# A change to a kernel

A Trainium2 kernel in raw Bass. Each change is traced through the code before it is run; then its result is given, and at the end why.

## The inputs

From the reference program:

~~~python
kernel_name = 'mk_cond_resid_d4_seqx_r8_0f8b9c'
~~~

The reference program's inputs, by name, type and shape:

~~~text
x: float32 [8, 128, 512]
itok_B_0_23: int32 [8]
itok_B_0_15: int32 [8]
itok_B_3_7: int32 [8]
itok_Bx16_0_63: int32 [8, 16]
itok_B_207_1644: int32 [8]
L0_cond_W: float32 [512, 512]
L0_cond_b: float32 [512]
L0_cond_lora_As: float32 [32, 512, 16]
L0_cond_lora_Bs: float32 [32, 16, 512]
L1_cond_weight: float32 [16, 512, 512]
L2_cond_A: float32 [8, 512, 16]
L2_cond_B: float32 [8, 16, 512]
L3_cond_Wq: float32 [4096, 512]
L3_cond_Wk: float32 [1024, 512]
L3_cond_Wv: float32 [1024, 512]
L3_cond_Wo: float32 [512, 4096]
L3_cond_q_norm_w: float32 [128]
L3_cond_k_norm_w: float32 [128]
L3_cond_k_cache: float32 [64, 32, 8, 128]
L3_cond_v_cache: float32 [64, 32, 8, 128]
~~~

## The kernel

This version passes the check below. Parts that the changes do not touch are left out, as marked.

~~~python
from contextlib import ExitStack
import numpy as np
import concourse.bass as bass
from concourse import mybir
ALU = mybir.AluOpType
ACT = mybir.ActivationFunctionType
F32 = mybir.dt.float32
F32R = mybir.dt.float32r
I32 = mybir.dt.int32
P = 128
B = 8
HID = 512
KT = HID // P
RANK = 16
SLOTS0, SLOTS1, SLOTS2 = 32, 16, 8
HQ, HK, D = 32, 8, 128
GROUP = HQ // HK
PAGES, PSIZE, NPP = 64, 32, 16
CACHE = NPP * PSIZE
CCH = CACHE // P
CH = CCH + 1
KEYS = CACHE + P
ROWS_PER_PAGE = PSIZE // CCH
UNITS = HK * B
WQKV = GROUP * D + 2 * D
WCOLS = KT * WQKV + GROUP * HID
WCH = WCOLS // B
AHEAD = B + 1
BLOCK = 32
NB = P // BLOCK
THETA = 10000.0
EPS = 1e-06
SCALE = 1.0 / float(np.sqrt(D))
LORA_SCALE = 2.0
NEG = -1e30
TWO_PI = 2.0 * np.pi
TURN_A = 6.28125
TURN_B = float(np.float32(np.round((TWO_PI - TURN_A) * 2.0**21) / 2.0**21))
TURN_C = float(TWO_PI - TURN_A - TURN_B)
ROUND_MAGIC = 1.5 * 2.0**23
PI_BELOW = float(np.nextafter(np.float32(np.pi), np.float32(0.0)))
def build(nc, x, x_t, ids0, ids1, ids2, table, lens, w0_t, bias0, lora_a, lora_b, w1_t, w2_b, w2_a,
          w_qkvo, q_norm, k_norm, k_rows, v_rows, inv_freq, row_in_table, ident_in, out):
    ctx = ExitStack()
    with ctx:
        def sem(name):
            return ctx.enter_context(nc.semaphore(name))
        def sb(name, shape, dt=F32, scope=ctx):
            return scope.enter_context(nc.sbuf_tensor(name, shape, dt))
        def pb(name, shape, scope=ctx):
            return scope.enter_context(nc.psum_tensor(name, shape, F32))
        w_hi = sb("w_hi", [P, 2, WCOLS], F32R)
        w_lo = sb("w_lo", [P, 2, WCOLS], F32R)
        w_raw = sb("w_raw", [P, 2, WCH])
# ... lines 55 to 59 left out
        ident = sb("ident", [P, P])
# ... lines 61 to 65 left out
        k_raw = sb("k_raw", [P, CCH * D])
# ... lines 67 to 69 left out
        xt_dram = nc.dram_tensor("xt_split", [B, P, 2, HID], F32).ap()
        w_raw_in = sem("w_raw_in")
        w_split = sem("w_split")
        w_rounded = sem("w_rounded")
# ... lines 74 to 76 left out
        def w_home(chunk):
            return ((chunk >> 3) & 1) * WCOLS + (chunk & 7) * WCH
        w_hi_flat = w_hi[:, :, :].rearrange("p s c -> p (s c)")
        w_lo_flat = w_lo[:, :, :].rearrange("p s c -> p (s c)")
        def weight_high(copy, chunk, raw):
            return copy(w_hi_flat[:, bass.ds(w_home(chunk), WCH)], raw)
        def weight_low(chunk, raw):
            hi = w_hi_flat[:, bass.ds(w_home(chunk), WCH)]
            lo = w_lo_flat[:, bass.ds(w_home(chunk), WCH)]
            return nc.gpsimd.tensor_tensor(lo, raw, hi.bitcast(F32), ALU.subtract)
        with ExitStack() as p1:
            def slot(s):
                return s % 2
# ... lines 90 to 136 left out
            def psem(name):
                return ctx.enter_context(nc.semaphore(name))
# ... lines 139 to 153 left out
            def one(t, at):
                return t[bass.ds(at, 1)].rearrange("a p k r -> p (a k) r") if len(t.shape) == 4 else t[bass.ds(at, 1)].rearrange("a p c -> (a p) c")
        with ExitStack() as p2:
            rot_a = sb("rot_a", [P, GROUP + 1, D], scope=p2)
            rot_b = sb("rot_b", [P, GROUP + 1, D], scope=p2)
            rot = sb("rot", [P, GROUP + 1, D], scope=p2)
            key_sum = sb("key_sum", [P, D], scope=p2)
# ... lines 161 to 165 left out
            kt_hi = sb("kt_hi", [P, 2 * KEYS], F32R, scope=p2)
            kt_lo = sb("kt_lo", [P, 2 * KEYS], F32R, scope=p2)
# ... lines 168 to 170 left out
            v_new = sb("v_new", [P, D], scope=p2)
            prob = sb("prob", [P, GROUP, KEYS], scope=p2)
            blocks = sb("blocks", [P, NB, CH, GROUP, BLOCK], scope=p2)
            prob_t = sb("prob_t", [P, NB, CH, GROUP, BLOCK], scope=p2)
            ot_hi = sb("ot_hi", [P, GROUP * P], F32R, scope=p2)
            ot_lo = sb("ot_lo", [P, GROUP * P], F32R, scope=p2)
            mask = sb("mask", [P, KEYS], scope=p2)
            low = sb("low", [P, GROUP], scope=p2)
            total = sb("total", [P, GROUP], scope=p2)
            inv = sb("inv", [P, GROUP], scope=p2)
# ... lines 181 to 187 left out
            def psem(name):
                return ctx.enter_context(nc.semaphore(name))
# ... lines 190 to 199 left out
            blocks_turned = psem("blocks_turned")
            pt_in = [psem(f"pt_in_{j}") for j in range(NB)]
            pv_done, ot_hi_out, ot_lo_out = psem("pv_done"), psem("ot_hi_out"), psem("ot_lo_out")
            out_proj, y_added, out_in = psem("out_proj"), psem("y_added"), psem("out_in")
            MIDDLE = KEYS - (512 - P)
            CUTS = ((KEYS - MIDDLE, KEYS), (0, KEYS - MIDDLE)), ((0, MIDDLE), (MIDDLE, KEYS))
            def keys_of(kt, u, lo, hi):
                return kt[:, bass.ds((u & 1) * KEYS + lo, hi - lo)]
            PAIR = 2 * P
            def next_value(u):
                return v_next[:, bass.ds((u & 1) * D, D)]
            def score_slot(h):
                return P + (h % 2) * KEYS
            with nc.Block() as block:
                @block.sync
                def _(sp):
# ... lines 216 to 273 left out
                    def next_input(u):
                        sp.wait_ge(kv_proj, u)
                        sp.nop(nofuse=True)
                        sp.dma_start(x_s[:, :, :].bitcast(F32), xt_dram[bass.ds(u & 7, 1), :, :, :].rearrange("a p s c -> p (a s) c")).then_inc(x_s_in, 16)
                    def place_blocks(n, first=False):
                        sp.wait_ge(blocks_turned, GROUP * (n + 1))
                        sp.nop(nofuse=True)
                        if not first:
                            sp.wait_ge(pv_done, 2 * n)
                        sp.nop(nofuse=True)
                        for a in range(NB):
                            for j in range(NB):
                                sp.dma_start(prob_t[j * BLOCK:(j + 1) * BLOCK, a, :, :, :].rearrange("p c h q -> p (c h q)"),
                                             blocks[a * BLOCK:(a + 1) * BLOCK, j, :, :, :].rearrange("p c h q -> p (c h q)")).then_inc(pt_in[j], 16)
                    def store_out(u):
                        sp.wait_ge(y_added, u + 1)
                        sp.nop(nofuse=True)
                        sp.dma_start(out[bass.ds(u & 7, 1), :, :].rearrange("a p c -> p (a c)"),
                                     y[:, bass.ds(u & 7, 1), :].rearrange("p a c -> p (a c)")).then_inc(out_in, 16)
                    def step(n, inputs, weights, finished, first=False):
                        if inputs:
                            next_input(n + 2)
                        if weights:
                            sp.wait_ge(w_split, n + AHEAD)
                            sp.nop(nofuse=True)
                            sp.dma_start(w_raw[:, 0, :], w_qkvo[bass.ds(n + AHEAD, 1), :, :].rearrange("a p c -> p (a c)")).then_inc(w_raw_in, 16)
                        place_blocks(n, first)
                        if finished:
                            store_out(n - 2)
                    sp.wait_ge(xt_stored, 32)
                    next_input(1)
                    sp.wait_ge(xt_stored, 16 * B)
                    step(0, True, True, False, first=True)
                    with sp.Fori(1, UNITS - AHEAD) as n:
                        step(n, True, True, False)
                    with sp.Fori(UNITS - AHEAD, UNITS - B + 2) as n:
                        step(n, True, False, False)
                    with sp.Fori(UNITS - B + 2, UNITS - 2) as n:
                        step(n, True, False, True)
# ... lines 313 to 318 left out
                def _(pool):
                    steps = [0]
                    def step(ins):
                        steps[0] += 1
                        ins.then_inc(pool_step, 1)
                        pool.wait_ge(pool_step, steps[0])
# ... lines 325 to 391 left out
                    def next_keys(u):
                        pool.wait_ge(kc_turned, u)
                        gather(u, k_row, k_row_set, k_raw, k_rows, k_in)
                    def next_values(u):
                        pool.wait_ge(pv_done, 2 * u)
                        gather(u, v_row, v_row_set, v_raw, v_rows, v_in)
                    def sum_queries(u, first=False):
                        pool.wait_ge(q_rotated, u + 1)
                        if not first:
                            pool.wait_ge(rot_turned, u)
                        nc.gpsimd.tensor_tensor(rot[:, 0:GROUP, :], rot_a[:, 0:GROUP, :], rot_b[:, 0:GROUP, :], ALU.add).then_inc(q_summed, 1)
                    def norm_factors(u):
                        pool.wait_ge(var_done, u + 1)
                        nc.gpsimd.tensor_tensor(rstd[:, :], var[:, :], neg_half[:, :], ALU.pow).then_inc(rstd_done, 1)
                    def move_new_value(u, values):
                        pool.wait_ge(vn_out, u + 1)
                        if values:
                            pool.wait_ge(pv_done, 2 * u)
                        pool.nop(nofuse=True)
                        nc.gpsimd.tensor_copy(v_new[:, :], next_value(u)).then_inc(vn_moved, 1)
                    def step(n, weights, keys, values, last):
                        if weights:
                            pool.wait_ge(w_rounded, n + AHEAD + 1)
                            weight_low(n + AHEAD, w_raw[:, 0, :]).then_inc(w_split, 1)
                        if not last:
                            sum_queries(n + 1)
                            norm_factors(n + 1)
                        if keys:
                            next_keys(n + 2)
                        move_new_value(n, values)
                        if values:
                            next_values(n)
                    sum_queries(0, first=True)
                    norm_factors(0)
                    next_keys(1)
                    step(0, True, True, False, False)
                    with pool.Fori(1, UNITS - AHEAD) as n:
                        step(n, True, True, True, False)
                    with pool.Fori(UNITS - AHEAD, UNITS - 2) as n:
                        step(n, False, True, True, False)
                    step(UNITS - 2, False, False, True, False)
                    step(UNITS - 1, False, False, True, True)
                @block.scalar
                def _(act):
                    def copy(dst, src):
                        return nc.scalar.activation(dst, src, ACT.Copy)
# ... lines 438 to 453 left out
                    def second_turned(e, first=False):
                        act.wait_ge(t2_done, e + 1)
                        if not first:
                            act.wait_ge(h2_done, e)
                        copy(x2t[:, :], ps_t2[:, :]).then_inc(t2_out, 1)
# ... lines 459 to 463 left out
                    def third_turned(e, first=False):
                        act.wait_ge(t3_done, e + 1)
                        if not first:
                            act.wait_ge(xt_stored, 16 * e)
                        copy(x3t[:, 0, :], ps_t3[:, :]).then_inc(t3_hi, 1)
                    def store(e):
                        act.wait_ge(t3_lo, e + 1)
                        act.dma_start(one(xt_dram, e), x3t[:, :, :].bitcast(F32)).then_inc(xt_stored, 16)
# ... lines 472 to 504 left out
                    def copy(dst, src):
                        return nc.scalar.activation(dst, src, ACT.Copy)
                    def square(src, h):
                        nc.scalar.activation(junk[:, h, :], src, ACT.Square, accum_out=sq[:, h:h + 1]).then_inc(sq_done, 1)
                    def query_squares(u, heads, first=False):
                        act.wait_ge(q_rotated, u + 1)
                        if not first:
                            act.wait_ge(var_done, u)
                        for h in heads:
                            square(ps_q[:, h * D:(h + 1) * D], h)
                    def key_squares(u):
                        act.wait_ge(kv_proj, u + 1)
                        square(ps_kv[:, 0:D], GROUP)
                    def scale_key(u):
                        act.wait_ge(key_summed, u + 1)
                        act.wait_ge(rstd_done, u + 1)
                        nc.scalar.activation(rot[:, GROUP, :], key_sum[:, :], ACT.Copy, scale=rstd[:, GROUP:GROUP + 1]).then_inc(key_scaled, 1)
                    def cached_high(u, first=False):
                        act.wait_ge(kc_turned, u + 1)
                        if not first:
                            act.wait_ge(scores, GROUP * (u - 1))
                        copy(keys_of(kt_hi, u, 0, CACHE), ps_x[:, :]).then_inc(kc_hi_out, 1)
                    def rotated_high(u):
                        act.wait_ge(rot_turned, u + 1)
                        copy(qt_hi[:, :], ps_q[:, :])
                        copy(keys_of(kt_hi, u, CACHE, KEYS), ps_kv[:, 2 * D:3 * D]).then_inc(qt_hi_out, 1)
                    def out_high(u, pair, first=False):
                        act.wait_ge(pv_done, 2 * u + pair + 1)
                        if not first:
                            act.wait_ge(out_proj, u)
                        copy(ot_hi[:, pair * PAIR:(pair + 1) * PAIR], ps_o[pair][:, 0:PAIR]).then_inc(ot_hi_out, 1)
                    def new_value(u, first=False):
                        if not first:
                            act.wait_ge(vn_moved, u - 1)
                        copy(next_value(u), ps_kv[:, D:2 * D]).then_inc(vn_out, 1)
                    def exps(n, h):
                        act.wait_ge(low_done, GROUP * n + h + 1)
                        nc.scalar.activation(prob[:, h, :], prob[:, h, :], ACT.Exp, bias=low[:, h:h + 1], scale=-1.0,
                                             accum_out=total[:, h:h + 1]).then_inc(exp_done, 1)
                    def normalize(n, h):
                        act.wait_ge(inv_done, GROUP * n + h + 1)
                        nc.scalar.activation(prob[:, h, :], prob[:, h, :], ACT.Copy, scale=inv[:, h:h + 1]).then_inc(prob_done, 1)
                    def step(n, last, first=False, second=False):
                        exps(n, 0)
                        exps(n, 1)
                        normalize(n, 0)
                        normalize(n, 1)
                        if not last:
                            query_squares(n + 1, range(GROUP))
                            key_squares(n + 1)
                            new_value(n + 1, first=first)
                            cached_high(n + 1, first=first)
                        exps(n, 2)
                        if not first:
                            out_high(n - 1, 0, first=second)
                        exps(n, 3)
                        if not last:
                            scale_key(n + 1)
                        normalize(n, 2)
                        if not first:
                            out_high(n - 1, 1, first=second)
                        if not last:
                            rotated_high(n + 1)
                        normalize(n, 3)
                    store(B - 2)
                    second_turned(B - 1)
                    query_squares(0, range(GROUP), first=True)
                    key_squares(0)
                    new_value(0, first=True)
                    second_low_rank(B - 1)
                    cached_high(0, first=True)
                    scale_key(0)
                    rotated_high(0)
                    third_turned(B - 1)
                    store(B - 1)
                    step(0, False, first=True)
                    step(1, False, second=True)
                    with act.Fori(2, UNITS - 1) as n:
                        step(n, False)
                    step(UNITS - 1, True)
                    out_high(UNITS - 1, 0)
                    out_high(UNITS - 1, 1)
                @block.tensor
                def _(pe):
                    def turn(dst, src, done):
                        for k in range(KT):
                            mm = nc.tensor.transpose(dst[:, k * P:(k + 1) * P], src[:, k * P:(k + 1) * P], ident[:, :])
                        mm.then_inc(done, 1)
# ... lines 593 to 631 left out
                    def layer_2_out(e, at):
                        pe.wait_ge(h2_out, e + 1)
                        nc.tensor.matmul(ps_l2[:, :], h2[:, :], a2[:, at, :], start=True, stop=True).then_inc(l2_done, 1)
# ... lines 635 to 672 left out
                    def weight_rows(unit, at, size):
                        home = ((unit >> 3) & 1) * WCOLS + at
                        return w_hi_flat[:, bass.ds(home, size)], w_lo_flat[:, bass.ds(home, size)]
# ... lines 676 to 682 left out
                    def project_queries(u, first=False):
                        pe.wait_ge(x_s_in, 16 * (u + 1))
                        if not first:
                            pe.wait_ge(w_split, ((u >> 3) << 3) + B)
                            pe.wait_ge(qt_lo_out, u)
                        project(ps_q[:, :], u, 0, GROUP * D).then_inc(q_proj, 1)
                    def project_new_key(u, first=False):
                        if not first:
                            pe.wait_ge(vn_out, u)
                        project(ps_kv[:, 0:2 * D], u, GROUP * D, 2 * D).then_inc(kv_proj, 1)
                    def turn_cached(u, added=None):
                        if added is not None:
                            pe.wait_ge(y_added, added)
                        pe.wait_ge(k_in, 16 * (u + 1))
                        for c in range(CCH):
                            mm = nc.tensor.transpose(ps_x[:, c * P:(c + 1) * P], k_raw[:, c * D:(c + 1) * D], ident[:, :])
                        mm.then_inc(kc_turned, 1)
                    def turn_rotated(u):
                        pe.wait_ge(q_summed, u + 1)
                        pe.wait_ge(key_scaled, u + 1)
                        for h in range(GROUP):
                            nc.tensor.transpose(ps_q[:, h * P:(h + 1) * P], rot[:, h, :], ident[:, :])
                        nc.tensor.transpose(ps_kv[:, 2 * D:3 * D], rot[:, GROUP, :], ident[:, :]).then_inc(rot_turned, 1)
                    def score_pair(n, pair):
                        pe.wait_ge(low_done, GROUP * n + 2 * pair)
                        heads = 2 * pair, 2 * pair + 1
                        def part(h, piece):
                            lo, hi = CUTS[h % 2][piece]
                            q = qt_hi[:, h * P:(h + 1) * P], qt_lo[:, h * P:(h + 1) * P]
                            return three(ps_s[:, score_slot(h) + lo:score_slot(h) + hi], q,
                                         (keys_of(kt_hi, n, lo, hi), keys_of(kt_lo, n, lo, hi)), True, True)
                        for h in heads:
                            part(h, 0)
                        for h in heads:
                            part(h, 1).then_inc(scores, 1)
                    def values(u, first=False):
                        pe.wait_ge(v_in, 16 * (u + 1))
                        pe.wait_ge(vn_moved, u + 1)
                        for j in range(NB):
                            pe.wait_ge(pt_in[j], 16 * NB * (u + 1))
                        if not first:
                            pe.wait_ge(ot_lo_out, 2 * u)
                        for pair in (0, 1):
                            for c in range(CH):
                                v = v_raw[:, c * D:(c + 1) * D] if c < CCH else v_new[:, :]
                                mm = nc.tensor.matmul(ps_o[pair][:, 0:PAIR], v,
                                                      prob_t[:, :, c, 2 * pair:2 * pair + 2, :].rearrange("p a h q -> p h a q"),
                                                      start=c == 0, stop=c == CH - 1)
                            mm.then_inc(pv_done, 1)
                    def put_out(u):
                        for h in range(GROUP):
                            if h % 2 == 0:
                                pe.wait_ge(ot_lo_out, 2 * u + h // 2 + 1)
                            ot = ot_hi[:, h * P:(h + 1) * P], ot_lo[:, h * P:(h + 1) * P]
                            mm = three(ps_x[:, :], ot, weight_rows(u, KT * WQKV + h * HID, HID), h == 0, h == GROUP - 1)
                        mm.then_inc(out_proj, 1)
                    def step(n, last, first=False, second=False, wait_added=True):
                        pe.wait_ge(qt_lo_out, n + 1)
                        pe.wait_ge(kc_lo_out, n + 1)
                        score_pair(n, 0)
                        if not last:
                            project_queries(n + 1)
                            project_new_key(n + 1)
                            turn_cached(n + 1, n - 1 if wait_added else None)
                        score_pair(n, 1)
                        if not first:
                            values(n - 1, first=second)
                        if not last:
                            turn_rotated(n + 1)
                        if not first:
                            pe.wait_ge(kc_lo_out, n + 1 if last else n + 2)
                            put_out(n - 1)
                    pe.wait_ge(w_split, B)
                    project_queries(0, first=True)
                    project_new_key(0, first=True)
                    pe.wait_ge(x2_out, B)
                    turn(ps_t2, x2[:, slot(B - 1), :], t2_done)
                    turn_cached(0)
                    layer_2_in(B // 2 - 1, 1)
                    layer_2_out(B - 1, slot(B - 1))
                    turn_rotated(0)
                    pe.wait_ge(x3_out, B)
                    pe.wait_ge(t3_lo, B - 1)
                    turn(ps_t3, x3, t3_done)
                    step(0, False, first=True, wait_added=False)
                    step(1, False, second=True, wait_added=False)
                    with pe.Fori(2, UNITS - 1) as n:
                        step(n, False)
                    step(UNITS - 1, True)
                    values(UNITS - 1)
                    put_out(UNITS - 1)
                @block.vector
                def _(dve):
                    def rest(dst, src, high):
                        return nc.vector.tensor_tensor(dst, src, high.bitcast(F32), ALU.subtract)
# ... lines 778 to 780 left out
                    def third_turned(e):
                        dve.wait_ge(t3_hi, e + 1)
                        rest(x3t[:, 1, :], ps_t3[:, :], x3t[:, 0, :]).then_inc(t3_lo, 1)
# ... lines 784 to 795 left out
                    def keep_sum(e):
                        dve.wait_ge(x3_out, e + 1)
                        nc.vector.tensor_copy(y[:, bass.ds(e, 1), :].rearrange("p a c -> p (a c)"), x3[:, :]).then_inc(y_out, 1)
# ... lines 799 to 844 left out
                    def rest(dst, src, high):
                        return nc.vector.tensor_tensor(dst, src, high.bitcast(F32), ALU.subtract)
                    def set_mask(u):
                        nc.vector.tensor_scalar(mask[:, 0:CACHE], pos[:, :], len_f[:, bass.ds(u & 7, 1)], NEG,
                                                ALU.is_ge, ALU.mult).then_inc(mask_set, 1)
# ... lines 850 to 881 left out
                    def gains(u, first=False):
                        dve.wait_ge(rstd_done, u + 1)
                        nc.vector.tensor_scalar(q_gain[:, :], rstd[:, 0:GROUP], -SCALE, None, ALU.mult).then_inc(gain_done, 1)
                    def weights_high(n):
                        dve.wait_ge(w_raw_in, 16 * (n + 1))
                        weight_high(nc.vector.tensor_copy, n + AHEAD, w_raw[:, 0, :]).then_inc(w_rounded, 1)
                    def cached_low(u):
                        dve.wait_ge(kc_hi_out, u + 1)
                        rest(keys_of(kt_lo, u, 0, CACHE), ps_x[:, :], keys_of(kt_hi, u, 0, CACHE)).then_inc(kc_lo_out, 1)
                    def rotated_low(u):
                        dve.wait_ge(qt_hi_out, u + 1)
                        rest(qt_lo[:, :], ps_q[:, :], qt_hi[:, :])
                        rest(keys_of(kt_lo, u, CACHE, KEYS), ps_kv[:, 2 * D:3 * D], keys_of(kt_hi, u, CACHE, KEYS)).then_inc(qt_lo_out, 1)
                    def out_low(u, pair):
                        dve.wait_ge(ot_hi_out, 2 * u + pair + 1)
                        half = slice(pair * PAIR, (pair + 1) * PAIR)
                        rest(ot_lo[:, half], ps_o[pair][:, 0:PAIR], ot_hi[:, half]).then_inc(ot_lo_out, 1)
                    def lowest(n, h):
                        dve.wait_ge(scores, GROUP * n + h + 1)
                        dve.nop(nofuse=True)
                        nc.vector.tensor_tensor_reduce(
                            out=prob[:, h, :], in0=ps_s[:, score_slot(h):score_slot(h) + KEYS], in1=mask[:, :], scale=q_gain[:, h:h + 1], scalar=3.0e38,
                            op0=ALU.add, op1=ALU.min, accum_out=low[:, h:h + 1]).then_inc(low_done, 1)
                    def inverse(n, h):
                        dve.wait_ge(exp_done, GROUP * n + h + 1)
                        nc.vector.reciprocal(inv[:, h:h + 1], total[:, h:h + 1]).then_inc(inv_done, 1)
                    def add_out(u):
                        dve.wait_ge(out_proj, u + 1)
                        yb = y[:, bass.ds(u & 7, 1), :].rearrange("p a c -> p (a c)")
                        nc.vector.tensor_tensor(yb, ps_x[:, :], yb, ALU.add).then_inc(y_added, 1)
                    def turn_blocks(n, h, first=False):
                        dve.wait_ge(prob_done, GROUP * n + h + 1)
                        if h == 0 and not first:
                            for j in range(NB):
                                dve.wait_ge(pt_in[j], 16 * NB * n)
                        nc.vector.transpose(blocks[:, :, :, h, :].rearrange("p j c q -> p c j q"),
                                            prob[:, h, :].rearrange("p (c j k) -> p c j k", c=CH, j=NB)).then_inc(blocks_turned, 1)
                    def step(n, weights, last, add=True, first=False):
                        if add:
                            add_out(n - 2)
                        if weights:
                            weights_high(n)
                        dve.wait_ge(mask_set, n + 1)
                        dve.wait_ge(gain_done, n + 1)
                        if not first:
                            dve.wait_ge(blocks_turned, GROUP * n)
                        lowest(n, 0)
                        lowest(n, 1)
                        inverse(n, 0)
                        inverse(n, 1)
                        if not last:
                            rotate_queries(n + 1)
                            rotate_queries_rest(n + 1)
                        turn_blocks(n, 0, first)
                        turn_blocks(n, 1)
                        if not last:
                            variances(n + 1)
                            rotate_key(n + 1)
                        lowest(n, 2)
                        lowest(n, 3)
                        if not last:
                            cached_low(n + 1)
                        if not first:
                            out_low(n - 1, 0)
                        inverse(n, 2)
                        inverse(n, 3)
                        if not first:
                            out_low(n - 1, 1)
                        turn_blocks(n, 2)
                        if not last:
                            rotated_low(n + 1)
                            gains(n + 1)
                        turn_blocks(n, 3)
                        if not last:
                            dve.wait_ge(low_done, GROUP * (n + 1))
                            set_mask(n + 1)
                    dve.wait_ge(tables_set, 1)
# ... lines 959 to 964 left out
                    dve.wait_ge(x2_out, B)
                    third_sum(B - 1, slot(B - 1))
                    gains(0)
                    cached_low(0)
                    rotated_low(0)
                    keep_sum(B - 1)
                    third_turned(B - 1)
                    dve.wait_ge(y_out, B)
                    nc.vector.memset(mask[:, CACHE:], 0.0)
                    set_mask(0)
                    step(0, True, False, add=False, first=True)
                    step(1, True, False, add=False)
                    with dve.Fori(2, UNITS - AHEAD) as n:
                        step(n, True, False)
                    with dve.Fori(UNITS - AHEAD, UNITS - 1) as n:
                        step(n, False, False)
                    step(UNITS - 1, False, True)
                    add_out(UNITS - 2)
                    out_low(UNITS - 1, 0)
                    out_low(UNITS - 1, 1)
                    add_out(UNITS - 1)
def kernel(x, itok_B_0_23, itok_B_0_15, itok_B_3_7, itok_Bx16_0_63, itok_B_207_1644, L0_cond_W, L0_cond_b,
# ... lines 987 to 994 left out
    def swap(a):
        return np.swapaxes(np.asarray(a), -1, -2)
# ... lines 997 to 1001 left out
    w_qkvo = np.concatenate([qkv, wo], axis=2).reshape(HK, P, B, WCH).transpose(0, 2, 1, 3).reshape(UNITS, P, WCH)
# ... lines 1003 to 1035 left out
    for name, a in arrays.items():
        a = np.ascontiguousarray(a)
        sent[f"{name}_dram"] = a
        args.append(nc.dram_tensor(f"{name}_dram", a.shape, mybir.dt.from_np(a.dtype), kind="ExternalInput").ap())
    args.append(nc.dram_tensor("out_dram", (B, P, HID), F32, kind="ExternalOutput").ap())
# ... lines 1041 to 1044 left out
~~~

## The check

Each version is built for the chip and then run in the instruction-level simulator with its race detector on. The run must end, and the outputs must be finite and agree with the reference within bounds. A version can fail by a data race, a semaphore race, a deadlock, NaN or inf, wrong values, a read of memory that it has not written, or a refusal by the build. The simulator fills memory that was never written with NaN and refuses most reads of bytes that still belong to an earlier tile. The race detector takes semaphore waits and drains, with what follows from them, as order. Queue order serves between TensorE's matmuls and transposes, except in the row-tile case below; on another engine it does not order a compute instruction's write after an earlier compute instruction's read, whatever the distance. It also counts as data races, when nothing orders them, two engines on one PSUM bank and 32-partition quadrant, reads included; two matmuls from different row tiles of one tiling mode into one bank and quadrant; and two Pool instructions in which different Q7 cores both read or both write the same 16 partitions, the cores being counted from each operand's start partition. A wait on an engine's compute instruction covers its earlier compute instructions. Most reads of SBUF or PSUM bytes last written under another tensor's name are refused, padding included.

## Change 1, to the kernel above

~~~diff
--- before.py
+++ after.py
@@ -154,6 +154,7 @@
             def one(t, at):
                 return t[bass.ds(at, 1)].rearrange("a p k r -> p (a k) r") if len(t.shape) == 4 else t[bass.ds(at, 1)].rearrange("a p c -> (a p) c")
         with ExitStack() as p2:
+            mask = sb("mask", [P, KEYS], scope=p2)
             rot_a = sb("rot_a", [P, GROUP + 1, D], scope=p2)
             rot_b = sb("rot_b", [P, GROUP + 1, D], scope=p2)
             rot = sb("rot", [P, GROUP + 1, D], scope=p2)
@@ -171,10 +172,9 @@
             v_new = sb("v_new", [P, D], scope=p2)
             prob = sb("prob", [P, GROUP, KEYS], scope=p2)
             blocks = sb("blocks", [P, NB, CH, GROUP, BLOCK], scope=p2)
-            prob_t = sb("prob_t", [P, NB, CH, GROUP, BLOCK], scope=p2)
+            prob_t = sb("prob_t", [P, 2 * NB * CH * GROUP * BLOCK], scope=p2)
             ot_hi = sb("ot_hi", [P, GROUP * P], F32R, scope=p2)
             ot_lo = sb("ot_lo", [P, GROUP * P], F32R, scope=p2)
-            mask = sb("mask", [P, KEYS], scope=p2)
             low = sb("low", [P, GROUP], scope=p2)
             total = sb("total", [P, GROUP], scope=p2)
             inv = sb("inv", [P, GROUP], scope=p2)
@@ -206,6 +206,13 @@
             def keys_of(kt, u, lo, hi):
                 return kt[:, bass.ds((u & 1) * KEYS + lo, hi - lo)]
             PAIR = 2 * P
+            RUN = CH * GROUP * BLOCK
+            def place_block(issuer, n, a, j):
+                issuer.dma_start(prob_t[j * BLOCK:(j + 1) * BLOCK, bass.ds((n & 1) * NB * RUN + a * RUN, RUN)],
+                                 blocks[a * BLOCK:(a + 1) * BLOCK, j, :, :, :].rearrange("p c h q -> p (c h q)")).then_inc(pt_in[j], 16)
+            def turned_probs(u, c, pair):
+                half = prob_t[:, bass.ds((u & 1) * NB * RUN, NB * RUN)]
+                return half.rearrange("p (a c h q) -> p h a c q", a=NB, c=CH, h=GROUP)[:, 2 * pair:2 * pair + 2, :, c, :]
             def next_value(u):
                 return v_next[:, bass.ds((u & 1) * D, D)]
             def score_slot(h):
@@ -275,16 +282,19 @@
                         sp.wait_ge(kv_proj, u)
                         sp.nop(nofuse=True)
                         sp.dma_start(x_s[:, :, :].bitcast(F32), xt_dram[bass.ds(u & 7, 1), :, :, :].rearrange("a p s c -> p (a s) c")).then_inc(x_s_in, 16)
+                    def next_weights(n):
+                        sp.wait_ge(w_split, n + AHEAD)
+                        sp.nop(nofuse=True)
+                        sp.dma_start(w_raw[:, 0, :], w_qkvo[bass.ds(n + AHEAD, 1), :, :].rearrange("a p c -> p (a c)")).then_inc(w_raw_in, 16)
                     def place_blocks(n, first=False):
                         sp.wait_ge(blocks_turned, GROUP * (n + 1))
                         sp.nop(nofuse=True)
                         if not first:
-                            sp.wait_ge(pv_done, 2 * n)
-                        sp.nop(nofuse=True)
-                        for a in range(NB):
+                            sp.wait_ge(pv_done, 2 * (n - 1))
+                            sp.nop(nofuse=True)
+                        for a in range(NB - 1):
                             for j in range(NB):
-                                sp.dma_start(prob_t[j * BLOCK:(j + 1) * BLOCK, a, :, :, :].rearrange("p c h q -> p (c h q)"),
-                                             blocks[a * BLOCK:(a + 1) * BLOCK, j, :, :, :].rearrange("p c h q -> p (c h q)")).then_inc(pt_in[j], 16)
+                                place_block(sp, n, a, j)
                     def store_out(u):
                         sp.wait_ge(y_added, u + 1)
                         sp.nop(nofuse=True)
@@ -294,19 +304,19 @@
                         if inputs:
                             next_input(n + 2)
                         if weights:
-                            sp.wait_ge(w_split, n + AHEAD)
-                            sp.nop(nofuse=True)
-                            sp.dma_start(w_raw[:, 0, :], w_qkvo[bass.ds(n + AHEAD, 1), :, :].rearrange("a p c -> p (a c)")).then_inc(w_raw_in, 16)
+                            next_weights(n + 1)
                         place_blocks(n, first)
                         if finished:
                             store_out(n - 2)
                     sp.wait_ge(xt_stored, 32)
                     next_input(1)
+                    next_weights(0)
                     sp.wait_ge(xt_stored, 16 * B)
                     step(0, True, True, False, first=True)
-                    with sp.Fori(1, UNITS - AHEAD) as n:
+                    step(1, True, True, False, first=True)
+                    with sp.Fori(2, UNITS - AHEAD - 1) as n:
                         step(n, True, True, False)
-                    with sp.Fori(UNITS - AHEAD, UNITS - B + 2) as n:
+                    with sp.Fori(UNITS - AHEAD - 1, UNITS - B + 2) as n:
                         step(n, True, False, False)
                     with sp.Fori(UNITS - B + 2, UNITS - 2) as n:
                         step(n, True, False, True)
@@ -409,7 +419,11 @@
                             pool.wait_ge(pv_done, 2 * u)
                         pool.nop(nofuse=True)
                         nc.gpsimd.tensor_copy(v_new[:, :], next_value(u)).then_inc(vn_moved, 1)
-                    def step(n, weights, keys, values, last):
+                    def step(n, weights, keys, last, first=False, second=False):
+                        if not first:
+                            move_new_value(n - 1, not second)
+                            if not second:
+                                next_values(n - 1)
                         if weights:
                             pool.wait_ge(w_rounded, n + AHEAD + 1)
                             weight_low(n + AHEAD, w_raw[:, 0, :]).then_inc(w_split, 1)
@@ -418,19 +432,19 @@
                             norm_factors(n + 1)
                         if keys:
                             next_keys(n + 2)
-                        move_new_value(n, values)
-                        if values:
-                            next_values(n)
                     sum_queries(0, first=True)
                     norm_factors(0)
                     next_keys(1)
-                    step(0, True, True, False, False)
-                    with pool.Fori(1, UNITS - AHEAD) as n:
-                        step(n, True, True, True, False)
+                    step(0, True, True, False, first=True)
+                    step(1, True, True, False, second=True)
+                    with pool.Fori(2, UNITS - AHEAD) as n:
+                        step(n, True, True, False)
                     with pool.Fori(UNITS - AHEAD, UNITS - 2) as n:
-                        step(n, False, True, True, False)
-                    step(UNITS - 2, False, False, True, False)
-                    step(UNITS - 1, False, False, True, True)
+                        step(n, False, True, False)
+                    step(UNITS - 2, False, False, False)
+                    step(UNITS - 1, False, False, True)
+                    move_new_value(UNITS - 1, True)
+                    next_values(UNITS - 1)
                 @block.scalar
                 def _(act):
                     def copy(dst, src):
@@ -519,11 +533,11 @@
                         act.wait_ge(key_summed, u + 1)
                         act.wait_ge(rstd_done, u + 1)
                         nc.scalar.activation(rot[:, GROUP, :], key_sum[:, :], ACT.Copy, scale=rstd[:, GROUP:GROUP + 1]).then_inc(key_scaled, 1)
-                    def cached_high(u, first=False):
+                    def cached_high(u, bank, first=False):
                         act.wait_ge(kc_turned, u + 1)
                         if not first:
                             act.wait_ge(scores, GROUP * (u - 1))
-                        copy(keys_of(kt_hi, u, 0, CACHE), ps_x[:, :]).then_inc(kc_hi_out, 1)
+                        copy(keys_of(kt_hi, u, 0, CACHE), bank[:, :]).then_inc(kc_hi_out, 1)
                     def rotated_high(u):
                         act.wait_ge(rot_turned, u + 1)
                         copy(qt_hi[:, :], ps_q[:, :])
@@ -544,7 +558,15 @@
                     def normalize(n, h):
                         act.wait_ge(inv_done, GROUP * n + h + 1)
                         nc.scalar.activation(prob[:, h, :], prob[:, h, :], ACT.Copy, scale=inv[:, h:h + 1]).then_inc(prob_done, 1)
-                    def step(n, last, first=False, second=False):
+                    def place_blocks(n, first=False):
+                        act.wait_ge(blocks_turned, GROUP * (n + 1))
+                        if not first:
+                            act.wait_ge(pv_done, 2 * (n - 1))
+                        for j in range(NB):
+                            place_block(act, n, NB - 1, j)
+                    def step(n, last, head=True, out=True, first=False):
+                        if head:
+                            out_high(n - 2, 1, first=first)
                         exps(n, 0)
                         exps(n, 1)
                         normalize(n, 0)
@@ -552,36 +574,37 @@
                         if not last:
                             query_squares(n + 1, range(GROUP))
                             key_squares(n + 1)
-                            new_value(n + 1, first=first)
-                            cached_high(n + 1, first=first)
+                            new_value(n + 1, first=not out)
                         exps(n, 2)
-                        if not first:
-                            out_high(n - 1, 0, first=second)
                         exps(n, 3)
+                        normalize(n, 2)
                         if not last:
                             scale_key(n + 1)
-                        normalize(n, 2)
-                        if not first:
-                            out_high(n - 1, 1, first=second)
+                            cached_high(n + 1, ps_o1, first=not out)
+                        normalize(n, 3)
                         if not last:
                             rotated_high(n + 1)
-                        normalize(n, 3)
+                        if out:
+                            out_high(n - 1, 0, first=not head)
+                        place_blocks(n, first=not head)
                     store(B - 2)
                     second_turned(B - 1)
                     query_squares(0, range(GROUP), first=True)
                     key_squares(0)
                     new_value(0, first=True)
                     second_low_rank(B - 1)
-                    cached_high(0, first=True)
+                    cached_high(0, ps_x, first=True)
                     scale_key(0)
                     rotated_high(0)
                     third_turned(B - 1)
                     store(B - 1)
-                    step(0, False, first=True)
-                    step(1, False, second=True)
-                    with act.Fori(2, UNITS - 1) as n:
+                    step(0, False, head=False, out=False)
+                    step(1, False, head=False)
+                    step(2, False, first=True)
+                    with act.Fori(3, UNITS - 1) as n:
                         step(n, False)
                     step(UNITS - 1, True)
+                    out_high(UNITS - 2, 1)
                     out_high(UNITS - 1, 0)
                     out_high(UNITS - 1, 1)
                 @block.tensor
@@ -690,12 +713,12 @@
                         if not first:
                             pe.wait_ge(vn_out, u)
                         project(ps_kv[:, 0:2 * D], u, GROUP * D, 2 * D).then_inc(kv_proj, 1)
-                    def turn_cached(u, added=None):
-                        if added is not None:
-                            pe.wait_ge(y_added, added)
+                    def turn_cached(u, bank, evicted=None):
+                        if evicted is not None:
+                            pe.wait_ge(ot_lo_out, evicted)
                         pe.wait_ge(k_in, 16 * (u + 1))
                         for c in range(CCH):
-                            mm = nc.tensor.transpose(ps_x[:, c * P:(c + 1) * P], k_raw[:, c * D:(c + 1) * D], ident[:, :])
+                            mm = nc.tensor.transpose(bank[:, c * P:(c + 1) * P], k_raw[:, c * D:(c + 1) * D], ident[:, :])
                         mm.then_inc(kc_turned, 1)
                     def turn_rotated(u):
                         pe.wait_ge(q_summed, u + 1)
@@ -715,7 +738,7 @@
                             part(h, 0)
                         for h in heads:
                             part(h, 1).then_inc(scores, 1)
-                    def values(u, first=False):
+                    def values(u, cached, first=False):
                         pe.wait_ge(v_in, 16 * (u + 1))
                         pe.wait_ge(vn_moved, u + 1)
                         for j in range(NB):
@@ -723,53 +746,57 @@
                         if not first:
                             pe.wait_ge(ot_lo_out, 2 * u)
                         for pair in (0, 1):
+                            if pair == 1:
+                                pe.wait_ge(kc_lo_out, cached)
                             for c in range(CH):
                                 v = v_raw[:, c * D:(c + 1) * D] if c < CCH else v_new[:, :]
-                                mm = nc.tensor.matmul(ps_o[pair][:, 0:PAIR], v,
-                                                      prob_t[:, :, c, 2 * pair:2 * pair + 2, :].rearrange("p a h q -> p h a q"),
+                                mm = nc.tensor.matmul(ps_o[pair][:, 0:PAIR], v, turned_probs(u, c, pair),
                                                       start=c == 0, stop=c == CH - 1)
                             mm.then_inc(pv_done, 1)
-                    def put_out(u):
+                    def put_out(u, first=False):
+                        if not first:
+                            pe.wait_ge(y_added, u)
+                        pe.wait_ge(ot_lo_out, 2 * u + 2)
                         for h in range(GROUP):
-                            if h % 2 == 0:
-                                pe.wait_ge(ot_lo_out, 2 * u + h // 2 + 1)
                             ot = ot_hi[:, h * P:(h + 1) * P], ot_lo[:, h * P:(h + 1) * P]
                             mm = three(ps_x[:, :], ot, weight_rows(u, KT * WQKV + h * HID, HID), h == 0, h == GROUP - 1)
                         mm.then_inc(out_proj, 1)
-                    def step(n, last, first=False, second=False, wait_added=True):
+                    def step(n, last, out=True, pv=True, first=False):
                         pe.wait_ge(qt_lo_out, n + 1)
                         pe.wait_ge(kc_lo_out, n + 1)
                         score_pair(n, 0)
                         if not last:
                             project_queries(n + 1)
+                        score_pair(n, 1)
+                        if not last:
                             project_new_key(n + 1)
-                            turn_cached(n + 1, n - 1 if wait_added else None)
-                        score_pair(n, 1)
-                        if not first:
-                            values(n - 1, first=second)
+                            turn_cached(n + 1, ps_o1, 2 * (n - 1) if out else None)
+                        if out:
+                            put_out(n - 2, first=first)
                         if not last:
                             turn_rotated(n + 1)
-                        if not first:
-                            pe.wait_ge(kc_lo_out, n + 1 if last else n + 2)
-                            put_out(n - 1)
+                        if pv:
+                            values(n - 1, n + 1 if last else n + 2, first=not out)
                     pe.wait_ge(w_split, B)
                     project_queries(0, first=True)
                     project_new_key(0, first=True)
                     pe.wait_ge(x2_out, B)
                     turn(ps_t2, x2[:, slot(B - 1), :], t2_done)
-                    turn_cached(0)
+                    turn_cached(0, ps_x)
                     layer_2_in(B // 2 - 1, 1)
                     layer_2_out(B - 1, slot(B - 1))
                     turn_rotated(0)
                     pe.wait_ge(x3_out, B)
                     pe.wait_ge(t3_lo, B - 1)
                     turn(ps_t3, x3, t3_done)
-                    step(0, False, first=True, wait_added=False)
-                    step(1, False, second=True, wait_added=False)
-                    with pe.Fori(2, UNITS - 1) as n:
+                    step(0, False, out=False, pv=False)
+                    step(1, False, out=False)
+                    step(2, False, first=True)
+                    with pe.Fori(3, UNITS - 1) as n:
                         step(n, False)
                     step(UNITS - 1, True)
-                    values(UNITS - 1)
+                    put_out(UNITS - 2)
+                    values(UNITS - 1, UNITS)
                     put_out(UNITS - 1)
                 @block.vector
                 def _(dve):
@@ -885,9 +912,9 @@
                     def weights_high(n):
                         dve.wait_ge(w_raw_in, 16 * (n + 1))
                         weight_high(nc.vector.tensor_copy, n + AHEAD, w_raw[:, 0, :]).then_inc(w_rounded, 1)
-                    def cached_low(u):
+                    def cached_low(u, bank):
                         dve.wait_ge(kc_hi_out, u + 1)
-                        rest(keys_of(kt_lo, u, 0, CACHE), ps_x[:, :], keys_of(kt_hi, u, 0, CACHE)).then_inc(kc_lo_out, 1)
+                        rest(keys_of(kt_lo, u, 0, CACHE), bank[:, :], keys_of(kt_hi, u, 0, CACHE)).then_inc(kc_lo_out, 1)
                     def rotated_low(u):
                         dve.wait_ge(qt_hi_out, u + 1)
                         rest(qt_lo[:, :], ps_q[:, :], qt_hi[:, :])
@@ -916,42 +943,42 @@
                                 dve.wait_ge(pt_in[j], 16 * NB * n)
                         nc.vector.transpose(blocks[:, :, :, h, :].rearrange("p j c q -> p c j q"),
                                             prob[:, h, :].rearrange("p (c j k) -> p c j k", c=CH, j=NB)).then_inc(blocks_turned, 1)
-                    def step(n, weights, last, add=True, first=False):
-                        if add:
-                            add_out(n - 2)
-                        if weights:
-                            weights_high(n)
+                    def step(n, weights, last, head=True, out=True, first=False):
+                        if head:
+                            out_low(n - 2, 1)
                         dve.wait_ge(mask_set, n + 1)
                         dve.wait_ge(gain_done, n + 1)
                         if not first:
                             dve.wait_ge(blocks_turned, GROUP * n)
                         lowest(n, 0)
                         lowest(n, 1)
+                        if weights:
+                            weights_high(n)
                         inverse(n, 0)
                         inverse(n, 1)
                         if not last:
                             rotate_queries(n + 1)
                             rotate_queries_rest(n + 1)
+                        lowest(n, 2)
+                        lowest(n, 3)
                         turn_blocks(n, 0, first)
-                        turn_blocks(n, 1)
                         if not last:
                             variances(n + 1)
                             rotate_key(n + 1)
-                        lowest(n, 2)
-                        lowest(n, 3)
-                        if not last:
-                            cached_low(n + 1)
-                        if not first:
-                            out_low(n - 1, 0)
+                        turn_blocks(n, 1)
                         inverse(n, 2)
                         inverse(n, 3)
-                        if not first:
-                            out_low(n - 1, 1)
+                        if head:
+                            add_out(n - 2)
                         turn_blocks(n, 2)
                         if not last:
                             rotated_low(n + 1)
                             gains(n + 1)
                         turn_blocks(n, 3)
+                        if not last:
+                            cached_low(n + 1, ps_o1)
+                        if out:
+                            out_low(n - 1, 0)
                         if not last:
                             dve.wait_ge(low_done, GROUP * (n + 1))
                             set_mask(n + 1)
@@ -965,20 +992,21 @@
                     dve.wait_ge(x2_out, B)
                     third_sum(B - 1, slot(B - 1))
                     gains(0)
-                    cached_low(0)
+                    cached_low(0, ps_x)
                     rotated_low(0)
                     keep_sum(B - 1)
                     third_turned(B - 1)
                     dve.wait_ge(y_out, B)
                     nc.vector.memset(mask[:, CACHE:], 0.0)
                     set_mask(0)
-                    step(0, True, False, add=False, first=True)
-                    step(1, True, False, add=False)
+                    step(0, True, False, head=False, out=False, first=True)
+                    step(1, True, False, head=False)
                     with dve.Fori(2, UNITS - AHEAD) as n:
                         step(n, True, False)
                     with dve.Fori(UNITS - AHEAD, UNITS - 1) as n:
                         step(n, False, False)
                     step(UNITS - 1, False, True)
+                    out_low(UNITS - 2, 1)
                     add_out(UNITS - 2)
                     out_low(UNITS - 1, 0)
                     out_low(UNITS - 1, 1)
~~~

### Trace

1. Hunks in order.
- SBUF: `mask` moves to the front of p2. `prob_t` becomes `[P, 5120]` fp32, two halves of 2560.
- `place_block` and `turned_probs` use half `n & 1`, with RUN = 5·4·32 = 640.
- SP: `next_weights` runs one step earlier. `place_blocks` issues a = 0..2 and waits `pv_done` 2(n-1).
- Pool: `move_new_value` and `next_values` for n-1 open step n.
- Act: `out_high(n-2,1)` opens the step, `cached_high` reads `ps_o1`, and `place_blocks` issues a = 3.
- PE: keys turn into `ps_o1`, `score_pair(n,1)` moves up, and `put_out` lags by two units. `values` waits `kc_lo_out` before pair 1.
- DVE: `out_low(n-2,1)` opens the step; `weights_high`, `lowest` 2 and 3, `add_out` and `cached_low` move.

2. `prob_t` overwrite. For n=0 and n=1 no wait is needed, since the halves are fresh. SP has `step(1, ..., first=True)`, and Act's step 1 gives `first=not head` = True. At n=2 both wait `pv_done` >= 2, so `values(0)` has read half 0. At n=63 the wait is 124, which is units 0..61, and half 1 was last read by `values(61)`. Closed.

3. Can the shared `pt_in[j]` be met by the wrong increments? Per unit each j gets three from SP and one from Act, 4·16 = 64, matching `16 * NB * (u + 1)`. Increments for n+1 need `blocks_turned` 4(n+2). DVE's `turn_blocks(n+1,0)` first waits `pt_in[j]` 64(n+1) for every j, so all of unit n's increments have landed. The Trainium skill's DMA page warns that two DMAs in flight on one semaphore can fill an intermediate count; here only the full sum is waited on. Those waits also protect `blocks` from being rewritten under either issuer's reads.

4. Layout. A block fills offset a·640 in its half, ordered c, h, q. `turned_probs` views `(a c h q)` and picks two h, all a, one c and all q: per partition 2×4×32 = 256 columns, PAIR, in the old h, a, q order. Writers j = 0..3 and a = 0..3 cover every partition and run. SBUF DMA steps stay within partitions after dim 0. Legal.

5. `ps_o1` as key bank. Step 0 turns keys 1 there, after `score_pair(0,1)` has waited `low_done` 2. That wait covers DVE's earlier `third_turned(B-1)`, and through `t3_hi` the Act reads of the first phase's tail. Step 1 has no eviction wait, but no values are in the bank yet, and `kc_lo_out` 2 at the step's head closes keys 1. Step 2 waits `ot_lo_out` 2, meaning (0,0) and (0,1). Step 62 waits 122, through (60,1). Key turning cannot destroy an unread output.

6. The reverse direction: `values(n-1)` pair 1 waits `kc_lo_out` n+2, which is `cached_low(n+1)`, itself behind `kc_hi_out`. At step 1 that is 3, at step 62 it is 64; last step and tail use 64, the final count. Act's next read of that bank, `out_high(n-1,1)`, waits `pv_done` 2n. No two engines meet in `ps_o1`. Its full-width use needs 512 columns; its declaration is left out.

7. `ps_x`. `cached_low(0)` finishes under `kc_lo_out` 1. `put_out(0)` runs in step 2 with `first=True`; `put_out(1)` waits `y_added` 1, and `put_out(62)` waits 62, supplied by DVE step 63. `put_out(63)` waits 63, supplied by `add_out(62)` after the loop. Order holds.

8. `ot_hi`. `out_high(0,0)` and `(0,1)` skip `out_proj`. `out_high(1,0)` in step 2 has `first=not head` = False and waits 1. In step n, `out_high(n-1,0)` waits `out_proj` n-1, which is `put_out(n-2)`, issued earlier in PE step n. `ot_hi_out` counts rise in order (0,0), (0,1), (1,0). Fine.

9. Is there a cycle in step n=10?
- DVE does `out_low(8,1)`; PE scores heads 0 and 1, projects queries 11, and scores 2 and 3 after `low_done` 42.
- DVE reaches `lowest` 2 and 3 after rotating queries 11, which are already projected.
- PE projects key 11 after `vn_out` 11, turns keys, then runs `put_out(8)` on `ot_lo_out` 18 and `y_added` 8. Both exist by then.
- Act's squares feed `variances(11)`, Pool's factors and `scale_key(11)`. `turn_rotated(11)`, `rotated_high` and `rotated_low` follow.
- DVE then does `turn_blocks(10,3)` and `cached_low(11)`. PE's `values(9)` pair 1 completes, and Act passes `out_high(9,0)` into `place_blocks(10)`.
- `turn_blocks(10,0)` needed unit 9's blocks, sent by SP's `place_blocks(9)` and at the end of Act step 9. No cycle.

10. Pool order. Before: K2, M0, W, S, N, K3, M1, V1. After: the same sequence with the loop boundary moved. V0 is outside these lines in both. `new_value(n+1)` waits `vn_moved` n, which Pool step n supplies from `pv_done` 2(n-1), PE step n-1. Closed.

11. Weights. SP calls load 0, then 1 and 2, then 3..54; DVE and Pool consume 0..54. Chunk n+10 waits `w_split` n+10, so `w_raw` is free. `next_weights(0)` waits 9, chunks 0..8; their first-phase code is partly left out. Does the later `put_out(7)` read weights already replaced? It runs in PE step 9. Group 2's first chunk touching output columns is chunk 20 (columns 2560..3199; output starts at 3072), written at n=11 after `lowest(11,1)` waited scores 46. For chunk 16, n=7 waits scores 30, after projections 7. Safe.

12. DVE write after read: `gains(n+1)` rewrites `q_gain` after `lowest(n,3)` read it; `inverse(n,3)` waits `exp_done`, which follows `low_done`. `set_mask` waits `low_done` itself. `lowest(n,h)` over `prob` waits `blocks_turned` 4n. `turn_rotated` overwrites `ps_q` and `ps_kv` only after `q_summed` and `key_scaled`, and Act's `new_value` precedes `scale_key`. Score bank reuse waits `low_done` 4n and 4n+2.

13. Output and tail. `store_out(n-2)` waits `y_added` n-1, given in DVE step n. At the end: `out_low(62,1)`, `put_out(62)`, `add_out(62)`, `values(63)`, both evictions to 128, `put_out(63)`, `add_out(63)`. Each has its supplier.

14. SBUF grows by 10240 bytes per partition. Printed shapes give 81920 for weights and 20480 for `prob_t`, but the full total cannot be formed. Moving `mask` shifts p2 addresses over those p1 released, and the p1 allocations are left out. Its writes stay late, after `dve.wait_ge(y_out, B)`. Nothing printed shows an overlap with a live buffer.

15. No printed access is left unordered. The riskiest new access is the key transpose into `ps_o1`, closed by `pe.wait_ge(ot_lo_out, evicted)` and by `pe.wait_ge(kc_lo_out, cached)`. The remaining doubt is the shifted SBUF layout. The forecast is a pass.

Verdict before the run: it passes the check (chance of passing: 79 in 100).

### Result

The version passed the check. It also gave the right result on a Trainium2 chip.

## Why change 1 passed

A near version failed with a semaphore race:

~~~text
SemaphoreRace: SP (I-443) increments semaphore 100:w_raw_in from 16 to 32 and is not ordered after DVE (I-3070)'s wait for it >= 16, which can be met by SP (I-436) (incremented it to 16) and also by this update: on hardware the wait may pass after either.
~~~

From that version to this one:

~~~diff
--- before.py
+++ after.py
@@ -79,6 +79,4 @@
         w_hi_flat = w_hi[:, :, :].rearrange("p s c -> p (s c)")
         w_lo_flat = w_lo[:, :, :].rearrange("p s c -> p (s c)")
-        def raw_weights(chunk):
-            return w_raw[:, bass.ds(chunk & 1, 1), :].rearrange("p a c -> p (a c)")
         def weight_high(copy, chunk, raw):
             return copy(w_hi_flat[:, bass.ds(w_home(chunk), WCH)], raw)
@@ -286,8 +284,7 @@
                         sp.dma_start(x_s[:, :, :].bitcast(F32), xt_dram[bass.ds(u & 7, 1), :, :, :].rearrange("a p s c -> p (a s) c")).then_inc(x_s_in, 16)
                     def next_weights(n):
-                        sp.wait_ge(w_split, n + AHEAD - 1)
+                        sp.wait_ge(w_split, n + AHEAD)
                         sp.nop(nofuse=True)
-                        sp.dma_start(w_raw[:, bass.ds((n + AHEAD) & 1, 1), :].rearrange("p a c -> p (a c)"),
-                                     w_qkvo[bass.ds(n + AHEAD, 1), :, :].rearrange("a p c -> p (a c)")).then_inc(w_raw_in, 16)
+                        sp.dma_start(w_raw[:, 0, :], w_qkvo[bass.ds(n + AHEAD, 1), :, :].rearrange("a p c -> p (a c)")).then_inc(w_raw_in, 16)
                     def place_blocks(n, first=False):
                         sp.wait_ge(blocks_turned, GROUP * (n + 1))
@@ -430,5 +427,5 @@
                         if weights:
                             pool.wait_ge(w_rounded, n + AHEAD + 1)
-                            weight_low(n + AHEAD, raw_weights(n + AHEAD)).then_inc(w_split, 1)
+                            weight_low(n + AHEAD, w_raw[:, 0, :]).then_inc(w_split, 1)
                         if not last:
                             sum_queries(n + 1)
@@ -915,5 +912,5 @@
                     def weights_high(n):
                         dve.wait_ge(w_raw_in, 16 * (n + 1))
-                        weight_high(nc.vector.tensor_copy, n + AHEAD, raw_weights(n + AHEAD)).then_inc(w_rounded, 1)
+                        weight_high(nc.vector.tensor_copy, n + AHEAD, w_raw[:, 0, :]).then_inc(w_rounded, 1)
                     def cached_low(u, bank):
                         dve.wait_ge(kc_hi_out, u + 1)
~~~

The easiest thing to break was the `w_raw_in` count, because the change issues the weight loads one step earlier. DVE's `dve.wait_ge(w_raw_in, 16 * (n + 1))` must be met only by load n and those before it.

What keeps it right is `sp.wait_ge(w_split, n + AHEAD)` in `next_weights`. With AHEAD = 9, load 1 waits for `w_split` 10. The tenth increment is Pool's `weight_low` of chunk 9. That follows `w_rounded` 10, which follows DVE's wait for `w_raw_in` 16. So the increment to 32 cannot begin before that wait has passed, and one raw buffer is enough.

The near version waited for `n + AHEAD - 1`. Load 1 then needed only 9, the same count that this version's load 0 needs. Its two alternating `w_raw` slots kept the bytes apart, but both loads shared one semaphore. The message names that case: SP's increment from 16 to 32 is not ordered after DVE's wait for 16. The rule is in the message. The DMA page gives the chip's reason: a later DMA's early engine completions can fill the count while the earlier one is still landing. The near version on a chip: not run.

The trace in hindsight. The forecast was right. Step 11 decided the risky place: "Chunk n+10 waits `w_split` n+10" recounts correctly, as do loads 0 to 54. It used that wait only to show that `w_raw` is free, and did not say that the same wait orders `w_raw_in`. Step 3 asked the shared-semaphore question for `pt_in`, and closed it through `turn_blocks`, but did not ask it of the loads. The result settles the open doubts of step 6 (full width of `ps_o1`) and of step 14 (SBUF space and shifted addresses), which rested on left-out lines. Step 5 stated no doubt, but its account of the first-phase readers of `ps_o1` also rested partly on left-out lines.

To carry over. When a change issues a DMA earlier on a semaphore that another engine waits on by count, check that the issuer's own wait follows the consumer's previous wait or the increments which that wait counts; a second buffer slot protects the bytes but not the count.
